# A change to a kernel

A Trainium2 kernel in raw Bass. Each change is traced through the code before it is run; then its result is given, and at the end why.

## The inputs

From the reference program:

~~~python
kernel_name = 'mk_vit_tower_d1_tok_img2048_r4_9c4b92'
~~~

The reference program's inputs, by name, type and shape:

~~~text
x: float32 [16, 192, 64, 2]
L0_tok_log_dt: float32 [192]
L0_tok_B_ri: float32 [192, 64, 2]
L0_tok_inv_A_real: float32 [192, 64]
L0_tok_A_imag: float32 [192, 64]
L0_attn_qk_w: float32 [512, 512]
L0_attn_vg_w: float32 [1024, 512]
L0_attn_o_w: float32 [512, 512]
L0_attn_a_w: float32 [16, 512]
L0_attn_b_w: float32 [16, 512]
L0_attn_b_bias: float32 [16]
L0_attn_beta_bias: float32 [16]
L0_attn_A_log: float32 [16]
L0_attn_dt_bias: float32 [16]
L0_attn_q_conv_w: float32 [256, 1, 4]
L0_attn_k_conv_w: float32 [256, 1, 4]
L0_attn_v_conv_w: float32 [512, 1, 4]
L0_ffn_gate_up_packed: int32 [2816, 64]
L0_ffn_gate_up_scales: float16 [4, 2816]
L0_ffn_down_packed: int32 [512, 176]
L0_ffn_down_scales: float16 [11, 512]
~~~

## The kernel

This version passes the check below. Parts that the changes do not touch are left out, as marked.

~~~python
import math
from contextlib import ExitStack
import concourse.bass as bass
from concourse import mybir
F32 = mybir.dt.float32
F16 = mybir.dt.float16
I32 = mybir.dt.int32
ALU = mybir.AluOpType
ACT = mybir.ActivationFunctionType
X = mybir.AxisListType.X
P = 128
B = 16
T = 192
C = 512
N = 64
H = 16
DK = 16
DV = 32
TC = 16
NCH = T // TC
TOK = TC * B
TT = P // B
NT = TOK // P
KC = C // P
TAPS = 4
HIST = (TAPS - 1) * B
QKV = 2 * H * DK + H * DV
NM = QKV // P
ROW = 2 * DK + DV + 2
FF = 1408
KF = FF // P
G = 128
NA, NB1, NB0 = KC, 8, 16
NJ = NA + NB1 + NB0
TWO_PI_INV = float(1.0 / (2.0 * math.pi))
ROUND = 1.5 * 2.0 ** 23
C1 = 6.28125
C2 = float(2.0 * math.pi - C1)
PI_SAFE = 3.1415925
EPS_LN = 1e-5
LN2_HIGH = 0.693359375
LN2_LOW = math.log(2.0) - LN2_HIGH
SETUP_ANGLES = 15 + 23
EPS_L2 = 1e-6
EPS_O = float(2.0 ** -23)
EPS_Y = 1e-6
NQK = 2 * H * DK
SIGN_EEM = -0x72000000
CODE_BUFFERS = 3
DECODED_AT = {(0, 0): range(2, 5), (0, 2): range(5, 7), (0, 3): range(7, 10), (0, 11): range(10, 11), (1, 1): range(11, 12), (1, 3): range(12, 13), (1, 4): range(13, 14)}
DOWN_PIECES = tuple((k, min(k + 2, KF)) for k in range(0, KF, 2))
UP_PIECES = 2 * KC
PIECES = UP_PIECES + len(DOWN_PIECES)
A_STEPS, A_TABLES = 24, 14
B_STEPS = 42
OUT_PARTS = ((0, 8), (8, 13), (13, TC))
OUT_DONE = 16 * 2 * len(OUT_PARTS)
GATE_BANKS = (2, 0)
C_STEPS = 19
R_STEPS = 10 * TC
CODE_SCALE = 2.0 ** 14
def program(nc, ins, out):
    ctx = ExitStack()
    def sb(name, shape, dt=F32):
        return ctx.enter_context(nc.sbuf_tensor(name, shape, dt))
    def sem(name):
        return ctx.enter_context(nc.semaphore(name))
    with ctx:
        ident = sb("ident", [P, P])
        jvec = sb("jvec", [P, NJ])
        turn = sb("turn", [P, 2, NJ])
        offs = sb("offs", [P, 2, NJ])
        sgn = sb("sgn", [P, 4])
        shift = sb("shift", [P, 1], I32)
        theta, rho, u1, u2 = (sb(n, [P, T]) for n in ("theta", "rho", "u1", "u2"))
# ... lines 76 to 89 left out
        ps = ctx.enter_context(nc.psum_tensor("ps", [P, 8, 512], F32))
        words = 21300
        arena = sb("arena", [P, words])
        def carve(start=0):
            at = [start]
            def take(*shape):
                size = math.prod(shape)
                a = arena[:, at[0]:at[0] + size]
                at[0] += size
                assert at[0] <= words, at[0]
                if len(shape) == 2:
                    a = a.rearrange("p (a b) -> p a b", b=shape[1])
                if len(shape) == 3:
                    a = a.rearrange("p (a b c) -> p a b c", b=shape[1], c=shape[2])
                return a
            take.at = at
            return take
        take = carve()
        cc = take(14, T)
        exps = take(2 * T + H)
        expw = [take(2 * T + H) for _ in range(3)]
        take = carve()
        ang, mag = take(TC, NJ), take(TC, NJ)
        tab = take(2, TC, NJ)
        f = take(3, TC, NA)
        lft, lft2 = take(TC, NA, B), take(TC * NA * B)
        rgt = take(TC, NB1, NB0)
        rgt2 = lft2.rearrange("p (t a b) -> p t a b", a=NB1, b=NB0)
        lft2 = lft2.rearrange("p (t a c) -> p t a c", a=NA, c=B)
        ab_end = take.at[0]
        take = carve()
        cv = take(NM, TOK)
        pk = take(NT, H, ROW)
        xn = take(NT, C)
        sq = xn
        gt = take(NT, C)
        take = carve(max(ab_end, take.at[0]))
        x1, x2 = take(TC, B), take(TC, B)
        htok = take(NT, C)
        xT = take(KC, TOK)
        whole = [xT.rearrange("p k n -> p (k n)")[:, v * TC * NJ:(v + 1) * TC * NJ].rearrange("p (t j) -> p t j", j=NJ) for v in range(2)]
        rgt3 = xT.rearrange("p k n -> p (k n)").rearrange("p (t a b) -> p t a b", a=NB1, b=NB0)
        hT = xT.rearrange("p k (t c) -> p k t c", c=B)
        rp = take(2, TC, ROW)
        ro = take(2, TC, DV)
        prod, prodq = (take(2 * DV * DK).rearrange("p (g v d) -> p g v d", g=2, d=DK) for _ in range(2))
        mem, delta, nbd = take(2, DV), take(2, DV), take(2, TC)
        codes_start = take.at[0]
        on, oT = take(NT, C), take(KC, TOK)
        x2n, x2T = on, oT
        squares = oT.rearrange("p k n -> p (k n)").rearrange("p (j n) -> p j n", j=NT)
        res = take(NT, C)
        sg = take(2, TOK)
        hid = take(KF, TOK)
        gtc = hid[:, 0:4, :].rearrange("p (j a) n -> p j (a n)", j=NT)
        take = carve(codes_start)
        codes = [take(FF).bitcast(I32) for _ in range(CODE_BUFFERS)]
        scales = [take(FF // 2).bitcast(F16) for _ in range(CODE_BUFFERS)]
        const_in, weights_in, dve_setup, act_setup, unpacked, decoded = (sem(n) for n in "const_in weights_in dve_setup act_setup unpacked decoded".split())
        codes_in = [sem("codes_in%d" % b) for b in range(CODE_BUFFERS)]
        x_in, a_dve, a_ang, a_trig, a_ops, a_pool, a_rgt, a_h, a_hT, a_tok, a_htok = (sem("a_" + n) for n in "x dve ang trig ops pool rgt h hT tok htok".split())
        b_dve, b_stats, b_rstd, b_scale, b_xn, b_xTp, b_xT = (sem("b_" + n) for n in "dve stats rstd scale xn xTp xT".split())
        b_qkv, b_cb, b_conv, b_silu, b_g, b_gt, b_ab = (sem("b_" + n) for n in "qkv cb conv silu g gt ab".split())
        b_z, b_e, b_one, b_ln, b_dec, b_exp, b_tr, b_pk, b_ss, b_rn, b_rows = (sem("b_" + n) for n in "z e one ln dec exp tr pk ss rn rows".split())
        b_pkout, b_hout, b_gout = sem("b_pkout"), sem("b_hout"), sem("b_gout")
        r_in, r_in2, r_prep, r_dve, r_pool, r_out = (sem("r_" + n) for n in "in in2 prep dve pool out".split())
        c_oin, c_hin, c_gin, c_sq, c_dve, c_ms, c_rn, c_yo, c_unit, c_on, c_oTp, c_oT = (sem("c_" + n) for n in "oin hin gin sq dve ms rn yo unit on oTp oT".split())
        c_att, c_stats, c_rstd, c_scale, c_x2, c_x2p, c_x2T = (sem("c_" + n) for n in "att stats rstd scale x2 x2p x2T".split())
        c_gu, c_sg, c_hid, c_down, c_sy, c_var, c_ry, c_res, c_out = (sem("c_" + n) for n in "gu sg hid down sy var ry res out".split())
        pkd = nc.dram_tensor("pk_scratch", (T, B * H, ROW), F32, kind="Internal").ap()
        od = nc.dram_tensor("o_scratch", (T, B * H, DV), F32, kind="Internal").ap()
        hd = nc.dram_tensor("h_scratch", (T * B, C), F32, kind="Internal").ap()
        gd = nc.dram_tensor("g_scratch", (T * B, C), F32, kind="Internal").ap()
        block = ctx.enter_context(nc.Block())
        N_CONST = 8 + 1 + 4 + 7
        def chunks(eng, body):
            for i in range(3):
                body(i, i if i < NCH else None, i - 1 if i >= 1 else None, i - 2 if i >= 2 else None)
            with eng.Fori(3, NCH) as i:
                body(i, i, i - 1, i - 2)
            for i in (NCH, NCH + 1):
                body(i, None, i - 1 if i == NCH else None, i - 2)
        def factors_right(half):
            full = [P, TT, NB1, NB0]
            ts = slice(half * TT, half * TT + TT)
            return ([tab[:, v, ts, NA:NA + NB1].unsqueeze(3).to_broadcast(full) for v in range(2)],
                    [tab[:, v, ts, NA + NB1:NJ].unsqueeze(2).to_broadcast(full) for v in range(2)])
        @block.sync
        def _(sp):
            for half in (slice(0, N), slice(N, P)):
                sp.dma_start(theta[half, :], ins["aim"]).then_inc(const_in, 16)
                sp.dma_start(exps[half, T:2 * T], ins["ainv"]).then_inc(const_in, 16)
                sp.dma_start(cc[half, 0, :], ins["br"]).then_inc(const_in, 16)
                sp.dma_start(cc[half, 1, :], ins["bi"]).then_inc(const_in, 16)
            def spread(dst, src, n):
                sp.dma_start(dst, src.rearrange("(o n) -> o n", o=1).to_broadcast([P, n])).then_inc(const_in, 16)
            spread(exps[:, 0:T], ins["log_dt"], T)
            spread(exps[:, 2 * T:2 * T + H], ins["A_log"], H)
            for q, name in enumerate(("dt_bias", "b_bias", "beta_bias")):
                spread(brow[:, q, :], ins[name], H)
            for dst, name in ((ident[:], "k_ident"), (jvec[:], "k_jvec"), (turn[:], "k_turn"), (offs[:], "k_offs"),
                              (sgn[:], "k_sgn"), (shift[:], "k_shift"), (taps[:], "taps")):
                sp.dma_start(dst, ins[name]).then_inc(const_in, 16)
            def load_codes(b, at, width, words, scale_row):
                sp.dma_start(codes[b][:, at:at + width], words.unsqueeze(1).to_broadcast([16, 8, width])).then_inc(codes_in[b], 16)
                sp.dma_start(scales[b][:, at:at + width], scale_row.to_broadcast([P, width])).then_inc(codes_in[b], 16)
            def load_piece(q):
                b = q % CODE_BUFFERS
                if q < UP_PIECES:
                    g, cols = q // 2, slice(q % 2 * FF, q % 2 * FF + FF)
                    load_codes(b, 0, FF, ins["gup"][16 * g:16 * g + 16, cols], ins["gus"][g:g + 1, cols])
                else:
                    k0, k1 = DOWN_PIECES[q - UP_PIECES]
                    for k in range(k0, k1):
                        load_codes(b, C * (k - k0), C, ins["dnp"][16 * k:16 * k + 16, :], ins["dns"][k:k + 1, :])
            for q in range(CODE_BUFFERS):
                load_piece(q)
            for dst, name in ((wqkv, "wqkv"), (wg, "wg"), (wab, "wab"), (wo, "wo")):
                sp.dma_start(dst[:], ins[name].rearrange("(k p) n -> p k n", p=P)).then_inc(weights_in, 16)
            def body(i, ab_, r, c):
                def outputs_out(x, part):
                    t0, t1 = OUT_PARTS[part]
                    sp.wait_ge(r_pool, 5 * TC * x + 5 * t1)
                    for g in range(2):
                        sp.dma_start(od[bass.ds(x * TC + t0, t1 - t0), g * P:g * P + P, :].rearrange("t q v -> q t v"),
                                     ro[:, g, t0:t1]).then_inc(r_out, 16)
                def rows_in(x, half, landed):
                    for g in range(2):
                        sp.dma_start(rp[:, g, half * TT:half * TT + TT], pkd[bass.ds(x * TC + half * TT, TT), g * P:g * P + P, :].rearrange("t q x -> q t x")).then_inc(landed, 16)
                def tile_rows(x, j):
                    return bass.ds(x * TOK + j * P, P)
                if ab_ is not None:
                    sp.wait_ge(a_ops, ab_)
                    for half in (slice(0, N), slice(N, P)):
                        sp.dma_start(x1[half], ins["xr"][:, bass.ds(ab_ * TC, TC), :]).then_inc(x_in, 16)
                        sp.dma_start(x2[half], ins["xi"][:, bass.ds(ab_ * TC, TC), :]).then_inc(x_in, 16)
                if isinstance(i, int) and i == 0:
                    for q in range(CODE_BUFFERS, PIECES):
# ... lines 228 to 233 left out
                if c is not None:
                    sp.wait_ge(c_sy, NT * c)
                    sp.wait_ge(r_out, OUT_DONE * c + OUT_DONE)
                    for j in range(NT):
                        sp.dma_start(on[:, j, :], od[bass.ds(c * TC + j * TT, TT)].rearrange("t (b h) v -> (t b) (h v)", b=B)).then_inc(c_oin, 16)
                if r is not None:
                    rows_in(r, 1, r_in2)
# ... lines 241 to 248 left out
                if ab_ is not None:
                    for j in range(NT):
                        sp.wait_ge(a_htok, NT * ab_ + j + 1)
                        sp.dma_start(hd[tile_rows(ab_, j), :], htok[:, j, :]).then_inc(b_hout, 16)
                if r is not None:
                    outputs_out(r, 0)
                    outputs_out(r, 1)
                def rows_out():
                    for j in range(NT):
                        sp.wait_ge(b_rows, NT * ab_ + j + 1)
                        sp.dma_start(pkd[bass.ds(ab_ * TC + j * TT, TT)].rearrange("t (b h) x -> (t b) (h x)", b=B),
                                     pk[:, j].rearrange("p h x -> p (h x)")).then_inc(b_pkout, 16)
                if ab_ is not None:
                    rows_out()
                    sp.wait_ge(b_pkout, 16 * NT * ab_ + 16 * NT)
                    rows_in(ab_, 0, r_in)
                    for j in range(NT):
# ... lines 266 to 273 left out
            chunks(sp, body)
            sp.wait_ge(c_out, 16 * TC * NCH)
            sp.wait_ge(b_hout, 16 * NT * NCH)
            sp.wait_ge(b_gout, 16 * NT * NCH)
            sp.wait_ge(b_pkout, 16 * NT * NCH)
            sp.wait_ge(r_out, OUT_DONE * NCH)
        @block.vector
        def _(dve):
            n = [0]
            def step(i):
                n[0] += 1
                i.then_inc(dve_setup, 1)
                dve.wait_ge(dve_setup, n[0])
# ... lines 287 to 361 left out
            def decode_piece(q):
                b = q % CODE_BUFFERS
                if q < UP_PIECES:
                    dst, width = wgu[:, q // 2, q % 2 * FF:q % 2 * FF + FF], FF
                    loads[b] += 2
                else:
                    k0, k1 = DOWN_PIECES[q - UP_PIECES]
                    dst, width = wflat[:, k0 * C:k1 * C], (k1 - k0) * C
                    loads[b] += 2 * (k1 - k0)
                code, value = codes[b][:, 0:width], codes[b].bitcast(F16)[:, 1:2 * width:2]
                dve.wait_ge(codes_in[b], 16 * loads[b])
                dve.tensor_scalar(code, code, shift[:, 0:1], 3, ALU.logical_shift_left, ALU.arith_shift_right).then_inc(unpacked, 1)
                dve.wait_ge(unpacked, 2 * q + 1)
                dve.tensor_scalar(code, code, SIGN_EEM, None, ALU.bitwise_and).then_inc(unpacked, 1)
                dve.wait_ge(unpacked, 2 * q + 2)
                dve.scalar_tensor_tensor(dst, value, CODE_SCALE, scales[b][:, 0:width], ALU.mult, ALU.mult).then_inc(decoded, 1)
            def body(i, ab_, r, c):
                count = {}
                def chain(s, x, per):
                    count[s] = [0, per]
                    def step(i, open_=0):
                        count[s][0] += 1
                        i.then_inc(s, 1)
                        dve.wait_ge(s, x * per + count[s][0] - open_)
                    return step
                def newton(step, y, v, tmp, made=None):
                    step(dve.tensor_tensor(tmp, y, y, ALU.mult))
                    step(dve.tensor_tensor(tmp, tmp, v, ALU.mult))
                    step(dve.tensor_scalar(tmp, tmp, -0.5, 1.5, ALU.mult, ALU.add))
                    if made is None:
                        step(dve.tensor_tensor(y, y, tmp, ALU.mult))
                    else:
                        dve.tensor_tensor(y, y, tmp, ALU.mult).then_inc(made, 1)
                def stats(step, stat, src, made):
                    for j in range(NT):
                        step(dve.bn_stats(stat[:, 6 * j:6 * j + 6], src[:, j, :]))
                    for j in range(NT):
                        dve.memset(stat[:, 31:32], 0.0)
                        step(dve.bn_aggr(stat[:, 12 + 2 * j:14 + 2 * j], stat[:, 6 * j:6 * j + 6]))
                    dve.tensor_scalar(stat[:, 16:18], stat[:, 13:16:2], EPS_LN, None, ALU.add).then_inc(made, 1)
                def scales_of(step, stat, rstd, x, made):
                    dve.wait_ge(rstd, 2 * x + 2)
                    newton(step, stat[:, 18:20], stat[:, 16:18], stat[:, 20:22])
                    dve.scalar_tensor_tensor(stat[:, 22:24], stat[:, 12:15:2], -1.0, stat[:, 18:20], ALU.mult, ALU.mult).then_inc(made, 1)
                if ab_ is not None:
                    a_step = chain(a_dve, ab_, A_STEPS)
                    b_step = chain(b_dve, ab_, B_STEPS)
                    tcs = bass.ds(ab_ * TC, TC)
                def over_j(a):
                    return a[:, tcs].unsqueeze(2).to_broadcast([P, TC, NJ])
                def over_t(a):
                    return a.unsqueeze(1).to_broadcast([P, TC, NJ])
                def over_a(a):
                    return a[:, tcs].unsqueeze(2).to_broadcast([P, TC, NA])
                def a_angles():
                    dve.wait_ge(b_pkout, 16 * NT * ab_)
                    dve.wait_ge(b_g, NT * ab_)
                    dve.wait_ge(b_tr, NT * ab_)
                    a_step(dve.tensor_tensor(ang, over_j(theta), over_t(jvec[:]), ALU.mult))
                    a_step(dve.tensor_tensor(mag, over_j(rho), over_t(jvec[:]), ALU.mult), 1)
                    a_step(dve.scalar_tensor_tensor(whole[0], ang, TWO_PI_INV, over_t(turn[:, 0, :]), ALU.mult, ALU.add), 1)
                    a_step(dve.scalar_tensor_tensor(whole[1], ang, TWO_PI_INV, over_t(turn[:, 1, :]), ALU.mult, ALU.add), 1)
                    for v in range(2):
                        a_step(dve.tensor_scalar(whole[v], whole[v], ROUND, -ROUND, ALU.add, ALU.add), 1)
                    for v in range(2):
                        a_step(dve.scalar_tensor_tensor(tab[:, v], whole[v], -C1, ang, ALU.mult, ALU.add), 1)
                    for v in range(2):
                        a_step(dve.scalar_tensor_tensor(tab[:, v], whole[v], -C2, tab[:, v], ALU.mult, ALU.add), 1)
                    for v in range(2):
                        a_step(dve.tensor_tensor(tab[:, v], tab[:, v], over_t(offs[:, v, :]), ALU.add), 1 - v)
                    dve.tensor_scalar(tab, tab, PI_SAFE, -PI_SAFE, ALU.min, ALU.max).then_inc(a_ang, 1)
                def a_left():
                    dve.wait_ge(a_trig, 2 * ab_ + 2)
                    for v in range(2):
                        a_step(dve.tensor_tensor(tab[:, v], tab[:, v], mag, ALU.mult), 1 - v)
                    ea, eb = tab[:, 0, :, 0:NA], tab[:, 1, :, 0:NA]
                    full = [P, TC, NA, B]
                    a_step(dve.tensor_tensor(f[:, 0], over_a(u1), ea, ALU.mult), 1)
                    a_step(dve.tensor_tensor(f[:, 2], over_a(u2), eb, ALU.mult))
                    a_step(dve.tensor_tensor(f[:, 0], f[:, 0], f[:, 2], ALU.add), 1)
                    a_step(dve.tensor_tensor(f[:, 1], over_a(u2), ea, ALU.mult), 1)
                    a_step(dve.tensor_tensor(f[:, 2], over_a(u1), eb, ALU.mult), 1)
                    dve.wait_ge(x_in, 64 * ab_ + 64)
                    a_step(dve.tensor_tensor(lft, x1.unsqueeze(2).to_broadcast(full), f[:, 0].unsqueeze(3).to_broadcast(full), ALU.mult), 1)
                    a_step(dve.tensor_tensor(f[:, 1], f[:, 1], f[:, 2], ALU.subtract))
                    a_step(dve.tensor_tensor(lft2, x2.unsqueeze(2).to_broadcast(full), f[:, 1].unsqueeze(3).to_broadcast(full), ALU.mult))
                    dve.tensor_tensor(lft, lft, lft2, ALU.add).then_inc(a_ops, 1)
                def a_right():
                    dve.wait_ge(a_ops, ab_ + 1)
                    dve.wait_ge(b_gout, 16 * NT * ab_)
                    pl, ql = factors_right(1)
                    a_step(dve.tensor_tensor(rgt[:, TT:TC], pl[0], ql[0], ALU.mult))
                    a_step(dve.tensor_tensor(rgt2, pl[1], ql[1], ALU.mult))
                    dve.tensor_tensor(rgt[:, TT:TC], rgt[:, TT:TC], rgt2, ALU.add).then_inc(a_rgt, 1)
                def b_norm():
                    dve.wait_ge(a_htok, NT * ab_ + NT)
                    stats(b_step, bstat, htok, b_stats)
                def b_norm_end():
                    scales_of(b_step, bstat, b_rstd, ab_, b_scale)
# ... lines 461 to 473 left out
                def b_gates():
                    dve.wait_ge(b_ab, ab_ + 1)
                    bias = brow[:, 0:2, :].rearrange("p a h -> p (a h)").unsqueeze(1).to_broadcast([P, NT, 2 * H])
                    b_step(dve.tensor_tensor(z, ps[:, 2, 0:NT * 2 * H].rearrange("p (j x) -> p j x", j=NT), bias, ALU.add))
                    b_step(dve.scalar_tensor_tensor(w[:, :, 0:H], za, -1.0, za, ALU.mult, ALU.min))
                    dve.tensor_scalar(w[:, :, H:2 * H], zb, -1.0, None, ALU.mult).then_inc(b_z, 1)
                def b_gates_mid():
                    dve.wait_ge(b_e, ab_ + 1)
                    b_step(dve.tensor_scalar(e, e, 1.0, None, ALU.add))
                    dve.reciprocal(w[:, :, H:2 * H], e[:, :, H:2 * H]).then_inc(b_one, 1)
                def b_gates_end():
                    dve.wait_ge(b_ln, ab_ + 1)
                    b_step(dve.scalar_tensor_tensor(za, za, 0.0, w[:, :, 0:H], ALU.max, ALU.add))
                    dve.tensor_tensor(za, za, brow[:, 3, :].unsqueeze(1).to_broadcast([P, NT, H]), ALU.mult).then_inc(b_dec, 1)
                def b_lengths():
                    dve.wait_ge(b_pk, 4 * NT * ab_ + 4 * NT)
                    for j in range(NT):
                        b_step(dve.tensor_reduce(e[:, j, :], sq[:, j, :].rearrange("p (h d) -> p h d", d=DK), X, ALU.add))
                    dve.tensor_scalar(e, e, EPS_L2, None, ALU.add).then_inc(b_ss, 1)
                def b_rows_end():
                    dve.wait_ge(b_rn, 2 * ab_ + 2)
                    y = sq[:, 0, 0:NT * 2 * H].rearrange("p (j x) -> p j x", j=NT)
                    ytmp = sq[:, 1, 0:NT * 2 * H].rearrange("p (j x) -> p j x", j=NT)
                    newton(b_step, y, e, ytmp)
                    yq = y.rearrange("p j (h a) -> p j h a", a=2)
                    b_step(dve.tensor_scalar(yq[:, :, :, 0], yq[:, :, :, 0], float(DK) ** -0.5, None, ALU.mult))
                    for j in range(NT):
                        for a in range(2):
                            b_step(dve.tensor_tensor(pk[:, j, :, a * DK:a * DK + DK], pk[:, j, :, a * DK:a * DK + DK],
                                                     yq[:, j, :, a].unsqueeze(2).to_broadcast([P, H, DK]), ALU.mult))
                        b_step(dve.tensor_scalar(pk[:, j, :, 64], w[:, j, H:2 * H], 2.0, None, ALU.mult))
                        dve.wait_ge(b_exp, ab_ + 1)
                        dve.tensor_copy(pk[:, j, :, 65], za[:, j, :]).then_inc(b_rows, 1)
# ... lines 507 to 509 left out
                def c_lengths():
                    for j in range(NT):
                        dve.wait_ge(c_sq, NT * c + j + 1)
                        c_step(dve.tensor_reduce(ms[:, j, :], squares[:, j, :].rearrange("p (h v) -> p h v", v=DV), X, ALU.add))
                    dve.tensor_scalar(ms, ms, 1.0 / DV, EPS_O, ALU.mult, ALU.add).then_inc(c_ms, 1)
                def c_scaled():
                    dve.wait_ge(c_rn, 2 * c + 2)
                    newton(c_step, yo, ms, otmp, c_yo)
                def c_residual():
                    dve.wait_ge(c_hin, 16 * NT * c + 16 * NT)
                    for j in range(NT):
                        dve.wait_ge(c_att, NT * c + j + 1)
                        c_step(dve.tensor_tensor(res[:, j, :], res[:, j, :], ps[:, 5 + j, :], ALU.add))
                    stats(c_step, cstat, res, c_stats)
                def c_norm_end():
                    scales_of(c_step, cstat, c_rstd, c, c_scale)
                def c_hidden(ms_):
                    for m in ms_:
                        dve.wait_ge(c_sg, KF * c + m + 1)
                        dve.tensor_tensor(hid[:, m, :], sg[:, m % 2, :], ps[:, 3 + m % 4, TOK:2 * TOK], ALU.mult).then_inc(c_hid, 1)
                ys = cstat[:, 24:26]
                def c_result_begin():
                    dve.wait_ge(c_sy, NT * c + NT)
                    dve.tensor_scalar(ys, ys, 1.0 / C, EPS_Y, ALU.mult, ALU.add).then_inc(c_var, 1)
                def c_result():
                    dve.wait_ge(c_ry, 2 * c + 2)
                    newton(c_step, cstat[:, 26:28], ys, cstat[:, 28:30])
                    for j in range(NT):
                        dve.scalar_tensor_tensor(res[:, j, :], ps[:, (7, 3)[j], :], cstat[:, 26 + j:27 + j], res[:, j, :],
                                                 ALU.mult, ALU.add).then_inc(c_res, 1)
# ... lines 540 to 543 left out
                def r_start(half):
                    ts = slice(half * TT, half * TT + TT)
                    dve.wait_ge((r_in, r_in2)[half], 32 * r + 32)
                    dve.scalar_tensor_tensor(nbd[:, :, ts], beta[:, :, ts], -1.0, dec[:, :, ts], ALU.mult, ALU.mult).then_inc(r_prep, 1)
                    for g in range(2):
                        dve.tensor_tensor(vb[:, g, ts], vb[:, g, ts], beta[:, g, ts].unsqueeze(2).to_broadcast([P, TT, DV]), ALU.mult).then_inc(r_prep, 1)
                def r_token(t):
                    old, new = state[:, t % 2], state[:, (t + 1) % 2]
                    full = [P, DV, DK]
                    k = 10 * t
                    kt = [rp[:, g, t, DK:2 * DK].unsqueeze(1).to_broadcast(full) for g in range(2)]
                    for g in range(2):
                        dve.wait_ge(r_dve, at + k - 1 + g if t > 0 else at)
                        dve.tensor_tensor(prod[:, g], old[:, g].rearrange("p (v d) -> p v d", d=DK), kt[g], ALU.mult).then_inc(r_dve, 1)
                    for g in range(2):
                        dve.wait_ge(r_dve, at + k + 1 + g)
                        dve.tensor_reduce(mem[:, g], prod[:, g], X, ALU.add).then_inc(r_dve, 1)
                    if t % TT == 0:
                        dve.wait_ge(r_prep, 3 * NT * r + 3 * (t // TT) + 3)
                    for g in range(2):
                        dve.wait_ge(r_dve, at + k + 3 + g)
                        dve.scalar_tensor_tensor(delta[:, g], mem[:, g], nbd[:, g, t:t + 1], vb[:, g, t], ALU.mult, ALU.add).then_inc(r_dve, 1)
                    for g in range(2):
                        dve.wait_ge(r_dve, at + k + 5 + g)
                        dve.tensor_tensor(prod[:, g], delta[:, g].unsqueeze(2).to_broadcast(full), kt[g], ALU.mult).then_inc(r_dve, 1)
                    if t >= 2:
                        dve.wait_ge(r_pool, 5 * TC * r + 5 * t - 9)
                    else:
                        dve.wait_ge(r_pool, 5 * TC * r)
                    for g in range(2):
                        dve.wait_ge(r_dve, at + k + 7 + g)
                        dve.scalar_tensor_tensor(new[:, g], old[:, g], dec[:, g, t:t + 1], prod[:, g].rearrange("p v d -> p (v d)"), ALU.mult, ALU.add).then_inc(r_dve, 1)
                first = isinstance(i, int) and i == 0
                if ab_ is not None:
                    a_angles()
                if first:
                    decode_piece(0)
                    decode_piece(1)
                for t in range(TC):
                    if r is not None:
                        if t % TT == 0:
                            r_start(t // TT)
                        r_token(t)
                    if t == 0:
                        if ab_ is not None:
                            a_left()
                        if c is not None:
                            c_lengths()
                        if ab_ is not None:
                            a_right()
                        if c is not None:
                            c_scaled()
                    if ab_ is not None:
                        if t == 2:
                            b_norm()
# ... lines 599 to 609 left out
                    if ab_ is not None:
# ... lines 611 to 613 left out
                            b_gates_mid()
                        if t == 12:
                            b_gates_end()
                        if t == 13:
                            b_lengths()
                        if t == 14:
                            b_rows_end()
                    for q in DECODED_AT.get((i, t), ()) if isinstance(i, int) else ():
                        decode_piece(q)
                if c is not None:
                    c_result_begin()
                    c_result()
                for s, (k, per) in count.items():
                    assert k == per, (s, k, per)
            chunks(dve, body)
        @block.gpsimd
        def _(pool):
            def body(i, ab_, r, c):
                full = [P, 2, DV, DK]
                if ab_ is not None:
                    pool.wait_ge(a_dve, A_STEPS * ab_ + A_TABLES)
                    pl, ql = factors_right(0)
                    pool.tensor_tensor(rgt[:, 0:TT], pl[0], ql[0], ALU.mult).then_inc(a_pool, 1)
                    pool.tensor_tensor(rgt3, pl[1], ql[1], ALU.mult).then_inc(a_pool, 1)
                    pool.wait_ge(a_pool, 2 * ab_ + 2)
                    pool.tensor_tensor(rgt[:, 0:TT], rgt[:, 0:TT], rgt3, ALU.add).then_inc(a_rgt, 1)
                for t in range(TC):
                    if r is not None:
                        at = 5 * TC * r + 5 * t
                        if t == 0:
                            pool.wait_ge(r_out, OUT_DONE * r)
                        pool.wait_ge(r_dve, R_STEPS * r + 10 * (t + 1))
                        pool.wait_ge(r_pool, at)
                        new4 = state[:, (t + 1) % 2].rearrange("p g (v d) -> p g v d", d=DK)
                        pool.tensor_tensor(prodq, new4, rp[:, :, t, 0:DK].unsqueeze(2).to_broadcast(full), ALU.mult).then_inc(r_pool, 1)
                        for q, width in enumerate((8, 4, 2, 1)):
                            pool.wait_ge(r_pool, at + q + 1)
                            dst = prodq[:, :, :, 0:width] if width > 1 else ro[:, :, t].unsqueeze(3)
                            pool.tensor_tensor(dst, prodq[:, :, :, 0:width], prodq[:, :, :, width:2 * width], ALU.add).then_inc(r_pool, 1)
                    if c is not None and t == 0:
                        pool.wait_ge(c_yo, c + 1)
                        for j in range(NT):
                            o3 = on[:, j, :].rearrange("p (h v) -> p h v", v=DV)
                            pool.tensor_tensor(o3, o3, ob[:, 1, j, :].unsqueeze(2).to_broadcast([P, H, DV]), ALU.mult).then_inc(c_unit, 1)
                        pool.wait_ge(c_gin, 16 * NT * c + 16 * NT)
                        for j in range(NT):
                            pool.wait_ge(c_unit, NT * c + j + 1)
                            pool.tensor_tensor(on[:, j, :], on[:, j, :], gtc[:, j, :], ALU.mult).then_inc(c_on, 1)
            chunks(pool, body)
        @block.scalar
        def _(act):
            act.wait_ge(const_in, 16 * N_CONST)
            act.wait_ge(dve_setup, SETUP_ANGLES)
            act.activation(cc[:, 5, :], cc[:, 5, :], ACT.Sin).then_inc(act_setup, 1)
            act.activation(cc[:, 6, :], cc[:, 6, :], ACT.Sin).then_inc(act_setup, 1)
            def body(i, ab_, r, c):
                def rsqrt(dst, src, ready_, x, made):
                    act.wait_ge(ready_, x + 1)
                    act.activation(dst, src, ACT.Ln).then_inc(made, 1)
                    act.wait_ge(made, 2 * x + 1)
                    act.activation(dst, dst, ACT.Exp, scale=-0.5).then_inc(made, 1)
                def evacuate(dst, bank, filled, x, done, count=NT):
                    for j in range(count):
                        act.wait_ge(filled, count * x + j + 1)
                        act.activation(dst[:, :, j * P:j * P + P], ps[:, bank + j, :].rearrange("p (k n) -> p k n", n=P), ACT.Copy).then_inc(done, 1)
                def normalized(dst, src, stat, scaled, x, done):
                    act.wait_ge(scaled, x + 1)
                    for j in range(NT):
                        act.activation(dst[:, j, :], src[:, j, :], ACT.Identity, scale=stat[:, 18 + j:19 + j], bias=stat[:, 22 + j:23 + j]).then_inc(done, 1)
                def convolution_in(ms):
                    for m in ms:
                        act.wait_ge(b_qkv, NM * ab_ + m + 1)
                        act.activation(cb[:, m, HIST:HIST + TOK], ps[:, m % 3, 0:TOK], ACT.Copy).then_inc(b_cb, 1)
                        act.wait_ge(b_cb, 2 * NM * ab_ + 2 * m + 1)
                        act.activation(cv[:, m, :], cb[:, m, 0:TOK], ACT.Copy, scale=taps[:, m, 0:1]).then_inc(b_cb, 1)
                def convolution_out(ms):
                    for m in ms:
                        act.wait_ge(b_conv, NM * ab_ + m + 1)
                        act.activation(cv[:, m, :], cv[:, m, :], ACT.Silu).then_inc(b_silu, 1)
                def gate(ms):
                    for m in ms:
                        act.wait_ge(c_gu, KF * c + m + 1)
                        act.wait_ge(c_hid, KF * c + max(m - 1, 0))
                        act.activation(sg[:, m % 2, :], ps[:, 3 + m % 4, 0:TOK], ACT.Silu).then_inc(c_sg, 1)
                if ab_ is not None:
                    act.wait_ge(a_ang, ab_ + 1)
                    act.activation(mag, mag, ACT.Exp).then_inc(a_trig, 1)
                    act.activation(tab, tab, ACT.Sin).then_inc(a_trig, 1)
                if c is not None:
                    for j in range(NT):
                        act.wait_ge(c_oin, 16 * NT * c + 16 * NT)
                        act.activation(squares[:, j, :], on[:, j, :], ACT.Square).then_inc(c_sq, 1)
                    rsqrt(ob[:, 1], ob[:, 0], c_ms, c, c_rn)
                if ab_ is not None:
                    for j in range(NT):
                        act.wait_ge(a_h, NT * ab_ + j + 1)
                        src = ps[:, j, :].rearrange("p (t a c) -> p t a c", a=NA, c=B)
                        act.activation(hT[:, :, j * TT:j * TT + TT, :].rearrange("p a t c -> p t a c"), src, ACT.Copy).then_inc(a_hT, 1)
                    for j in range(NT):
                        act.wait_ge(a_tok, NT * ab_ + j + 1)
                        act.wait_ge(b_hout, 16 * NT * ab_)
                        act.activation(htok[:, j, :], ps[:, j, :], ACT.Copy).then_inc(a_htok, 1)
                if c is not None:
                    evacuate(oT, 3, c_oTp, c, c_oT)
                if ab_ is not None:
                    rsqrt(bstat[:, 18:20], bstat[:, 16:18], b_stats, ab_, b_rstd)
                    normalized(xn, htok, bstat, b_scale, ab_, b_xn)
                    evacuate(xT, 0, b_xTp, ab_, b_xT)
                if c is not None:
# ... lines 723 to 746 left out
                if ab_ is not None:
                    convolution_out(range(6, NM))
                    act.wait_ge(b_z, ab_ + 1)
                    act.activation(ab[:, 2], ab[:, 1], ACT.Exp).then_inc(b_e, 1)
                if c is not None:
                    gate(range(8, KF))
                if ab_ is not None:
                    act.wait_ge(b_one, ab_ + 1)
                    act.activation(ab[:, 1, :, 0:H], ab[:, 2, :, 0:H], ACT.Ln).then_inc(b_ln, 1)
                    for j in range(NT):
                        act.wait_ge(b_tr, NT * ab_ + j + 1)
                        qk = ps[:, 0, :].rearrange("p (a h d) -> p a h d", a=2, d=DK)
                        at = 4 * NT * ab_ + 4 * j
# ... lines 760 to 764 left out
                    act.wait_ge(b_dec, ab_ + 1)
                    act.activation(ab[:, 0, :, 0:H], ab[:, 0, :, 0:H], ACT.Exp).then_inc(b_exp, 1)
                    y = sq[:, 0, 0:NT * 2 * H].rearrange("p (j x) -> p j x", j=NT)
                    rsqrt(y, ab[:, 2], b_ss, ab_, b_rn)
                if c is not None:
                    for j in range(NT):
                        act.wait_ge(c_down, NT * c + j + 1)
                        act.activation(on[:, j, :], ps[:, (7, 3)[j], :], ACT.Square, accum_out=cstat[:, 24 + j:25 + j]).then_inc(c_sy, 1)
                    rsqrt(cstat[:, 26:28], cstat[:, 24:26], c_var, c, c_ry)
                if ab_ is not None:
                    for j in range(NT):
                        act.wait_ge(b_g, NT * ab_ + j + 1)
                        act.activation(gt[:, j, :], ps[:, GATE_BANKS[j], :], ACT.Silu).then_inc(b_gt, 1)
            chunks(act, body)
        @block.tensor
        def _(pe):
            pe.wait_ge(const_in, 16 * N_CONST)
            pe.wait_ge(weights_in, 16 * 4)
            def transposed(bank, src, pieces, done):
                for k in range(pieces):
                    mm = pe.transpose(ps[:, bank, k * P:k * P + P], src(k), ident[:])
                if done is not None:
                    mm.then_inc(done, 1)
            def product(dst, left, right, pieces, done):
                for k in range(pieces):
                    mm = pe.matmul(dst, left(k), right(k), start=(k == 0), stop=(k == pieces - 1))
                if done is not None:
                    mm.then_inc(done, 1)
            def body(i, ab_, r, c):
                def a_mixer():
                    pe.wait_ge(a_ops, ab_ + 1)
                    pe.wait_ge(a_rgt, NT * ab_ + NT)
                    pe.wait_ge(b_gt, NT * ab_)
                    pe.wait_ge(b_xT, NT * ab_)
                    for t in range(TC):
                        mm = pe.matmul(ps[:, t // TT, (t % TT) * 64:(t % TT) * 64 + 64],
                                       rgt[:, t].rearrange("p a b -> p (a b)"),
                                       lft[:, t].rearrange("p a b -> p (a b)"), start=True, stop=True)
                        if t % TT == TT - 1:
                            mm.then_inc(a_h, 1)
                    pe.wait_ge(a_hT, NT * ab_ + NT)
                    for j in range(NT):
                        transposed(j, lambda k: hT[:, k, j * TT:j * TT + TT, :].rearrange("p t c -> p (t c)"), KC, a_tok)
                def b_turn():
                    pe.wait_ge(a_htok, NT * ab_ + NT)
                    for j in range(NT):
                        pe.wait_ge(b_xn, NT * ab_ + j + 1)
                        transposed(j, lambda k: xn[:, j, k * P:k * P + P], KC, b_xTp)
                    pe.wait_ge(b_xT, NT * ab_ + NT)
                def b_qkv_of(ms):
                    for m in ms:
                        if m >= 3:
                            pe.wait_ge(b_cb, 2 * NM * ab_ + 2 * m - 5)
                        product(ps[:, m % 3, 0:TOK], lambda k: wqkv[:, k, m * P:m * P + P], lambda k: xT[:, k, :], KC, b_qkv)
                def b_gates():
                    pe.wait_ge(b_cb, 2 * NM * ab_ + 2 * NM)
                    for j in range(NT):
                        for k in range(KC):
                            mm = pe.matmul(ps[:, 2, j * 2 * H:(j + 1) * 2 * H], xT[:, k, j * P:j * P + P], wab[:, k, :], start=(k == 0), stop=(k == KC - 1))
                    mm.then_inc(b_ab, 1)
                def b_gate_rows(j):
                    product(ps[:, GATE_BANKS[j], :], lambda k: xT[:, k, j * P:j * P + P], lambda k: wg[:, k, :], KC, b_g)
                def b_rows_of(j):
                    if j == 0:
                        pe.wait_ge(b_silu, NM * ab_ + NM)
                    pe.wait_ge(b_pk, 4 * NT * ab_ + 4 * j)
                    transposed(0, lambda k: cv[:, k, j * P:j * P + P], 4, None)
                    transposed(1, lambda k: cv[:, 4 + k, j * P:j * P + P], 4, b_tr)
                def c_attention():
                    for j in range(NT):
                        pe.wait_ge(c_on, NT * c + j + 1)
                        pe.wait_ge(c_res, NT * c)
                        transposed(3 + j, lambda k: on[:, j, k * P:k * P + P], KC, c_oTp)
                    pe.wait_ge(c_oT, NT * c + NT)
                    for j in range(NT):
                        product(ps[:, 5 + j, :], lambda k: oT[:, k, j * P:j * P + P], lambda k: wo[:, k, :], KC, c_att)
                def c_turn():
                    for j in range(NT):
                        pe.wait_ge(c_x2, NT * c + j + 1)
                        transposed(3 + j, lambda k: x2n[:, j, k * P:k * P + P], KC, c_x2p)
# ... lines 845 to 852 left out
                def c_down_of():
                    pe.wait_ge(c_hid, KF * c + KF)
                    for j in range(NT):
                        product(ps[:, (7, 3)[j], :], lambda k: hid[:, k, j * P:j * P + P], lambda k: wdn[:, k, :], KF, c_down)
# ... lines 857 to 894 left out
_OUT = (B, T, C)
def kernel(**inputs):
# ... lines 897 to 914 left out
    turn = np.zeros((P, 2, NJ), np.float32)
# ... lines 916 to 922 left out
    host.update(k_ident=np.eye(P, dtype=np.float32), k_jvec=np.tile(j, (P, 1)), k_turn=turn,
# ... lines 924 to 926 left out
    aps = {k: nc.dram_tensor("in_" + k, v.shape, mybir.dt.from_np(v.dtype), kind="ExternalInput").ap() for k, v in host.items()}
    o = nc.dram_tensor("out_0", _OUT, F32, kind="ExternalOutput").ap()
# ... lines 929 to 932 left out
~~~

## The check

Each version is built for the chip and then run in the instruction-level simulator with its race detector on. The run must end, and the outputs must be finite and agree with the reference within bounds. A version can fail by a data race, a semaphore race, a deadlock, NaN or inf, wrong values, a read of memory that it has not written, or a refusal by the build. The simulator fills memory that was never written with NaN and refuses most reads of bytes that still belong to an earlier tile.

## Change 1, to the kernel above

~~~diff
--- before.py
+++ after.py
@@ -51,7 +51,8 @@
 DOWN_PIECES = tuple((k, min(k + 2, KF)) for k in range(0, KF, 2))
 UP_PIECES = 2 * KC
 PIECES = UP_PIECES + len(DOWN_PIECES)
-A_STEPS, A_TABLES = 24, 14
+ANGLE_STEPS = 12
+A_STEPS, A_TABLES = 12, 2
 B_STEPS = 42
 OUT_PARTS = ((0, 8), (8, 13), (13, TC))
 OUT_DONE = 16 * 2 * len(OUT_PARTS)
@@ -122,12 +123,12 @@
         pk = take(NT, H, ROW)
         xn = take(NT, C)
         sq = xn
+        whole = [xn.rearrange("p j n -> p (j n)")[:, v * TC * NJ:(v + 1) * TC * NJ].rearrange("p (t j) -> p t j", j=NJ) for v in range(2)]
         gt = take(NT, C)
         take = carve(max(ab_end, take.at[0]))
         x1, x2 = take(TC, B), take(TC, B)
         htok = take(NT, C)
         xT = take(KC, TOK)
-        whole = [xT.rearrange("p k n -> p (k n)")[:, v * TC * NJ:(v + 1) * TC * NJ].rearrange("p (t j) -> p t j", j=NJ) for v in range(2)]
         rgt3 = xT.rearrange("p k n -> p (k n)").rearrange("p (t a b) -> p t a b", a=NB1, b=NB0)
         hT = xT.rearrange("p k (t c) -> p k t c", c=B)
         rp = take(2, TC, ROW)
@@ -147,7 +148,7 @@
         scales = [take(FF // 2).bitcast(F16) for _ in range(CODE_BUFFERS)]
         const_in, weights_in, dve_setup, act_setup, unpacked, decoded = (sem(n) for n in "const_in weights_in dve_setup act_setup unpacked decoded".split())
         codes_in = [sem("codes_in%d" % b) for b in range(CODE_BUFFERS)]
-        x_in, a_dve, a_ang, a_trig, a_ops, a_pool, a_rgt, a_h, a_hT, a_tok, a_htok = (sem("a_" + n) for n in "x dve ang trig ops pool rgt h hT tok htok".split())
+        x_in, a_angle_steps, a_dve, a_ang, a_trig, a_ops, a_pool, a_rgt, a_h, a_hT, a_tok, a_htok = (sem("a_" + n) for n in "x angle_steps dve ang trig ops pool rgt h hT tok htok".split())
         b_dve, b_stats, b_rstd, b_scale, b_xn, b_xTp, b_xT = (sem("b_" + n) for n in "dve stats rstd scale xn xTp xT".split())
         b_qkv, b_cb, b_conv, b_silu, b_g, b_gt, b_ab = (sem("b_" + n) for n in "qkv cb conv silu g gt ab".split())
         b_z, b_e, b_one, b_ln, b_dec, b_exp, b_tr, b_pk, b_ss, b_rn, b_rows = (sem("b_" + n) for n in "z e one ln dec exp tr pk ss rn rows".split())
@@ -164,11 +165,12 @@
         N_CONST = 8 + 1 + 4 + 7
         def chunks(eng, body):
             for i in range(3):
-                body(i, i if i < NCH else None, i - 1 if i >= 1 else None, i - 2 if i >= 2 else None)
-            with eng.Fori(3, NCH) as i:
-                body(i, i, i - 1, i - 2)
+                body(i, i, i - 1 if i >= 1 else None, i - 2 if i >= 2 else None, i + 1)
+            with eng.Fori(3, NCH - 1) as i:
+                body(i, i, i - 1, i - 2, i + 1)
+            body(NCH - 1, NCH - 1, NCH - 2, NCH - 3, None)
             for i in (NCH, NCH + 1):
-                body(i, None, i - 1 if i == NCH else None, i - 2)
+                body(i, None, i - 1 if i == NCH else None, i - 2, None)
         def factors_right(half):
             full = [P, TT, NB1, NB0]
             ts = slice(half * TT, half * TT + TT)
@@ -206,7 +208,7 @@
                 load_piece(q)
             for dst, name in ((wqkv, "wqkv"), (wg, "wg"), (wab, "wab"), (wo, "wo")):
                 sp.dma_start(dst[:], ins[name].rearrange("(k p) n -> p k n", p=P)).then_inc(weights_in, 16)
-            def body(i, ab_, r, c):
+            def body(i, ab_, r, c, ahead):
                 def outputs_out(x, part):
                     t0, t1 = OUT_PARTS[part]
                     sp.wait_ge(r_pool, 5 * TC * x + 5 * t1)
@@ -375,7 +377,34 @@
                 dve.tensor_scalar(code, code, SIGN_EEM, None, ALU.bitwise_and).then_inc(unpacked, 1)
                 dve.wait_ge(unpacked, 2 * q + 2)
                 dve.scalar_tensor_tensor(dst, value, CODE_SCALE, scales[b][:, 0:width], ALU.mult, ALU.mult).then_inc(decoded, 1)
-            def body(i, ab_, r, c):
+            def a_angles(x):
+                tcs = bass.ds(x * TC, TC)
+                count = [0]
+                def over_j(a):
+                    return a[:, tcs].unsqueeze(2).to_broadcast([P, TC, NJ])
+                def over_t(a):
+                    return a.unsqueeze(1).to_broadcast([P, TC, NJ])
+                def a_step(i, open_=0):
+                    count[0] += 1
+                    i.then_inc(a_angle_steps, 1)
+                    dve.wait_ge(a_angle_steps, ANGLE_STEPS * x + count[0] - open_)
+                dve.wait_ge(b_tr, NT * x)
+                a_step(dve.tensor_tensor(ang, over_j(theta), over_t(jvec[:]), ALU.mult))
+                a_step(dve.tensor_tensor(mag, over_j(rho), over_t(jvec[:]), ALU.mult), 1)
+                a_step(dve.scalar_tensor_tensor(whole[0], ang, TWO_PI_INV, over_t(turn[:, 0, :]), ALU.mult, ALU.add), 1)
+                a_step(dve.scalar_tensor_tensor(whole[1], ang, TWO_PI_INV, over_t(turn[:, 1, :]), ALU.mult, ALU.add), 1)
+                for v in range(2):
+                    a_step(dve.tensor_scalar(whole[v], whole[v], ROUND, -ROUND, ALU.add, ALU.add), 1)
+                for v in range(2):
+                    a_step(dve.scalar_tensor_tensor(tab[:, v], whole[v], -C1, ang, ALU.mult, ALU.add), 1)
+                for v in range(2):
+                    a_step(dve.scalar_tensor_tensor(tab[:, v], whole[v], -C2, tab[:, v], ALU.mult, ALU.add), 1)
+                for v in range(2):
+                    a_step(dve.tensor_tensor(tab[:, v], tab[:, v], over_t(offs[:, v, :]), ALU.add), 1 - v)
+                dve.tensor_scalar(tab, tab, PI_SAFE, -PI_SAFE, ALU.min, ALU.max).then_inc(a_ang, 1)
+                assert count[0] == ANGLE_STEPS
+            a_angles(0)
+            def body(i, ab_, r, c, ahead):
                 count = {}
                 def chain(s, x, per):
                     count[s] = [0, per]
@@ -407,31 +436,11 @@
                     a_step = chain(a_dve, ab_, A_STEPS)
                     b_step = chain(b_dve, ab_, B_STEPS)
                     tcs = bass.ds(ab_ * TC, TC)
-                def over_j(a):
-                    return a[:, tcs].unsqueeze(2).to_broadcast([P, TC, NJ])
-                def over_t(a):
-                    return a.unsqueeze(1).to_broadcast([P, TC, NJ])
                 def over_a(a):
                     return a[:, tcs].unsqueeze(2).to_broadcast([P, TC, NA])
-                def a_angles():
-                    dve.wait_ge(b_pkout, 16 * NT * ab_)
-                    dve.wait_ge(b_g, NT * ab_)
-                    dve.wait_ge(b_tr, NT * ab_)
-                    a_step(dve.tensor_tensor(ang, over_j(theta), over_t(jvec[:]), ALU.mult))
-                    a_step(dve.tensor_tensor(mag, over_j(rho), over_t(jvec[:]), ALU.mult), 1)
-                    a_step(dve.scalar_tensor_tensor(whole[0], ang, TWO_PI_INV, over_t(turn[:, 0, :]), ALU.mult, ALU.add), 1)
-                    a_step(dve.scalar_tensor_tensor(whole[1], ang, TWO_PI_INV, over_t(turn[:, 1, :]), ALU.mult, ALU.add), 1)
-                    for v in range(2):
-                        a_step(dve.tensor_scalar(whole[v], whole[v], ROUND, -ROUND, ALU.add, ALU.add), 1)
-                    for v in range(2):
-                        a_step(dve.scalar_tensor_tensor(tab[:, v], whole[v], -C1, ang, ALU.mult, ALU.add), 1)
-                    for v in range(2):
-                        a_step(dve.scalar_tensor_tensor(tab[:, v], whole[v], -C2, tab[:, v], ALU.mult, ALU.add), 1)
-                    for v in range(2):
-                        a_step(dve.tensor_tensor(tab[:, v], tab[:, v], over_t(offs[:, v, :]), ALU.add), 1 - v)
-                    dve.tensor_scalar(tab, tab, PI_SAFE, -PI_SAFE, ALU.min, ALU.max).then_inc(a_ang, 1)
                 def a_left():
                     dve.wait_ge(a_trig, 2 * ab_ + 2)
+                    dve.wait_ge(b_pkout, 16 * NT * ab_)
                     for v in range(2):
                         a_step(dve.tensor_tensor(tab[:, v], tab[:, v], mag, ALU.mult), 1 - v)
                     ea, eb = tab[:, 0, :, 0:NA], tab[:, 1, :, 0:NA]
@@ -575,7 +584,7 @@
                         dve.scalar_tensor_tensor(new[:, g], old[:, g], dec[:, g, t:t + 1], prod[:, g].rearrange("p v d -> p (v d)"), ALU.mult, ALU.add).then_inc(r_dve, 1)
                 first = isinstance(i, int) and i == 0
                 if ab_ is not None:
-                    a_angles()
+                    a_left()
                 if first:
                     decode_piece(0)
                     decode_piece(1)
@@ -585,8 +594,6 @@
                             r_start(t // TT)
                         r_token(t)
                     if t == 0:
-                        if ab_ is not None:
-                            a_left()
                         if c is not None:
                             c_lengths()
                         if ab_ is not None:
@@ -620,6 +627,8 @@
                             b_rows_end()
                     for q in DECODED_AT.get((i, t), ()) if isinstance(i, int) else ():
                         decode_piece(q)
+                if ahead is not None:
+                    a_angles(ahead)
                 if c is not None:
                     c_result_begin()
                     c_result()
@@ -628,10 +637,11 @@
             chunks(dve, body)
         @block.gpsimd
         def _(pool):
-            def body(i, ab_, r, c):
+            def body(i, ab_, r, c, ahead):
                 full = [P, 2, DV, DK]
                 if ab_ is not None:
                     pool.wait_ge(a_dve, A_STEPS * ab_ + A_TABLES)
+                    pool.wait_ge(b_g, NT * ab_)
                     pl, ql = factors_right(0)
                     pool.tensor_tensor(rgt[:, 0:TT], pl[0], ql[0], ALU.mult).then_inc(a_pool, 1)
                     pool.tensor_tensor(rgt3, pl[1], ql[1], ALU.mult).then_inc(a_pool, 1)
@@ -666,7 +676,12 @@
             act.wait_ge(dve_setup, SETUP_ANGLES)
             act.activation(cc[:, 5, :], cc[:, 5, :], ACT.Sin).then_inc(act_setup, 1)
             act.activation(cc[:, 6, :], cc[:, 6, :], ACT.Sin).then_inc(act_setup, 1)
-            def body(i, ab_, r, c):
+            def a_trig_of(x):
+                act.wait_ge(a_ang, x + 1)
+                act.activation(mag, mag, ACT.Exp).then_inc(a_trig, 1)
+                act.activation(tab, tab, ACT.Sin).then_inc(a_trig, 1)
+            a_trig_of(0)
+            def body(i, ab_, r, c, ahead):
                 def rsqrt(dst, src, ready_, x, made):
                     act.wait_ge(ready_, x + 1)
                     act.activation(dst, src, ACT.Ln).then_inc(made, 1)
@@ -695,10 +710,6 @@
                         act.wait_ge(c_gu, KF * c + m + 1)
                         act.wait_ge(c_hid, KF * c + max(m - 1, 0))
                         act.activation(sg[:, m % 2, :], ps[:, 3 + m % 4, 0:TOK], ACT.Silu).then_inc(c_sg, 1)
-                if ab_ is not None:
-                    act.wait_ge(a_ang, ab_ + 1)
-                    act.activation(mag, mag, ACT.Exp).then_inc(a_trig, 1)
-                    act.activation(tab, tab, ACT.Sin).then_inc(a_trig, 1)
                 if c is not None:
                     for j in range(NT):
                         act.wait_ge(c_oin, 16 * NT * c + 16 * NT)
@@ -775,6 +786,8 @@
                     for j in range(NT):
                         act.wait_ge(b_g, NT * ab_ + j + 1)
                         act.activation(gt[:, j, :], ps[:, GATE_BANKS[j], :], ACT.Silu).then_inc(b_gt, 1)
+                if ahead is not None:
+                    a_trig_of(ahead)
             chunks(act, body)
         @block.tensor
         def _(pe):
@@ -790,7 +803,7 @@
                     mm = pe.matmul(dst, left(k), right(k), start=(k == 0), stop=(k == pieces - 1))
                 if done is not None:
                     mm.then_inc(done, 1)
-            def body(i, ab_, r, c):
+            def body(i, ab_, r, c, ahead):
                 def a_mixer():
                     pe.wait_ge(a_ops, ab_ + 1)
                     pe.wait_ge(a_rgt, NT * ab_ + NT)
~~~

### Trace

1. Hunks in order.
 - Constants: `ANGLE_STEPS = 12`, `A_STEPS, A_TABLES = 12, 2`.
 - `whole` moves from `xT` to `xn`.
 - New semaphore `a_angle_steps`.
 - `chunks` passes a fifth argument. It peels chunk 11 off the loop, which becomes `Fori(3, NCH - 1)`.
 - The SP, Pool and PE bodies take `ahead`. Pool also gains `pool.wait_ge(b_g, NT * ab_)`.
 - DVE: `a_angles(x)` is hoisted, called once with 0 and then near each body's end with `ahead`. It keeps the `b_tr` wait and drops `b_pkout` and `b_g`. `a_left` gains the `b_pkout` wait and runs before `r_token(0)`.
 - ACT: `a_trig_of(0)` precedes the loop, and `a_trig_of(ahead)` ends each body.

2. Arena addresses in words. First view: `cc` 0-2688, `exps` 2688-3088, `expw` 3088-3488, 3488-3888, 3888-4288. Second view: `ang` 0-448, `mag` 448-896, `tab` 896-1792, `f` 1792-1984, `lft` 1984-3008, `lft2` 3008-4032, `rgt` 4032-6080. Third view: `cv` 0-2048, `pk` 2048-4160, `xn` 4160-5184, `gt` 5184-6208. Then `x1`, `x2` 6208-6720, `htok` 6720-7744, `xT` 7744-8768. `whole` takes 2 x 16 x 28 = 896 words, now at 4160-5056, inside the 1024 of `xn`. No sizes grow.

3. Step counts. In `a_angles`: ang 1, mag 2, whole 3 and 4, round 5 and 6, C1 7 and 8, C2 9 and 10, offs 11 and 12. The assert on 12 holds. In `a_left`: table products 1 and 2, five `f` steps to 7, `lft` 8, subtract 9, `lft2` 10. `a_right` adds 11 and 12, so `A_STEPS` is 12. Pool's wait becomes 12x+2, which is the second table product, as 24x+14 was before. The end-of-body assert also holds.

4. Open waits inside `a_angles`. Step 3 is issued after a wait for 12x+1, so `ang` is finished. Step 5 reads `whole[0]` after a wait for 12x+3; step 6 reads `whole[1]` after 12x+4. Step 9 follows a wait for 7, step 10 for 8, step 11 for 9+1-1 = 9 (it reads `tab[:, 0]`, made by 9), and step 12 for 10. Step 12 waits in full, so the clamp sees both halves. ScalarE and VectorE queues are strict FIFO in the Trainium skill's PSUM page, and all these increments come from one engine, so each count names one instruction.

5. Trips. i = 0, 1, 2 pass `ahead` 1, 2, 3. The loop i = 3..10 passes 4..11. Body 11 passes None, as do 12 and 13. With the call for 0, the angle sets are 0..11, once each. `a_ang` reaches x+1 and `a_trig` 2x+2 for each. The last table slice is `ds(11*16, 16)`, ending at 192 = T. `i + 1` in the loop is the same kind of expression as `i - 1`. Chunk 11 is now a Python integer, but `DECODED_AT` has keys only for 0 and 1, and `first` tests for 0. All five engines' bodies are printed with the new signature.

6. Does `a_angles(ahead)` overwrite live `cv`? It writes 0-1792. The last readers are the PE transposes in `b_rows_of`, whose last increments `b_tr`. `dve.wait_ge(b_tr, NT * x)` with x = ahead asks for both of the current chunk. DVE passed `b_pk` in `b_lengths` already, so the wait also costs nothing. `convolution_out` writes precede `b_silu`, which precedes those transposes. Closed.

7. Does `whole` in `xn` overwrite live `sq`? `y` and `ytmp` sit in `sq`. `b_rows_end` runs at t == 14 on DVE, before the call, and each product reading `yq` is a `b_step` with a full wait. ACT's writes of `y` are covered by `b_rn`, and the squares read by `b_lengths` by its `b_pk` wait. PE's reads of `xn` ended before `b_xTp`, then ACT's `b_xT`, then QKV, then `b_silu` and `b_tr`. PE's reads of `rgt` at the same words are earlier still. No open access remains.

8. Was the removed `b_pkout` needed in `a_angles`? The output DMA reads `pk` 2048-4160. The angles write 0-1792 and from 4160, which touches neither side of it. The first DVE write into `pk` words by the next chunk is `lft` at 1984-3008, after `dve.wait_ge(b_pkout, 16 * NT * ab_)` in `a_left`. Pool's `rgt[:, 0:TT]` is 4032-5056, whose first 128 words are `pk`. Pool waits for `a_dve` at 12x+2, incremented after DVE passed `b_pkout`, so the order is transitive.

9. Was the removed `b_g` needed? It guarded `xT` against `whole`, which no longer lies there. Pool's `rgt3` still does, and the new `pool.wait_ge(b_g, NT * ab_)` orders it after the gate products reading `xT`. DVE's `a_right` writes 5056-6080 over `gt` and keeps `b_gout`. For x at least 1, DVE also gets `b_g` through `a_trig`, since ACT passes `b_g` before `a_trig_of(ahead)`.

10. First chunk. `whole` now overlaps the third `expw` at 4160-4288 during `a_angles(0)`. The setup lines and `exact_exp` are left out. The printed setup `step` waits after each instruction on the same engine, and `cc` overlapped `ang`, `mag` and `tab` here before. ACT's two setup Sin calls precede its `a_trig_of(0)`. Nothing printed leaves an access of `expw` open, though the unseen lines cannot be checked.

11. Does `tab` get overwritten while Pool still reads it? Pool reads `tab` before its `a_rgt`; `a_mixer` waits for `a_rgt`, and everything up to `b_tr` follows. DVE's own `a_right` reads are stepped or earlier than the same chain.

12. ACT no longer starts a body behind DVE's full previous body, since `a_ang` now fires before `c_result`. ACT's first writes are `squares` in `oT`: PE's reads as `x2T` ended before `c_gu`, which ACT waited for in `gate`. It reads `on` after `c_oin`. `ob[:, 1]` follows `c_ms`. `oT` evacuation follows `c_oTp`, behind PE's `c_res` wait. `cstat` accumulators are written later, after `c_down`. Nothing uncovered.

13. Cycles. At a body's end ACT finishes `c_sy`, `c_ry` and `b_gt`, then waits for `a_ang`. DVE gives `a_ang` first and then waits for `c_sy` and `c_ry`; both come from earlier ACT instructions. The next `a_left` waits for `a_trig`, `b_pkout` and `x_in`. SP issues x at its body's start, needing only `a_ops` of the chunk before. In body 0, SP does not wait for a decode before x. Pool waits for two table products that DVE now issues before any token. `b_g` comes from the previous PE body. No cycle is visible in the printed lines.

14. `a_ops` is raised earlier, so `a_mixer` may start sooner on banks 0 and 1. Its `b_gt` wait comes after ACT's row copies in ACT's order, and after the bank 0 gate read. No collision opens. `a_angle_steps` brings the named semaphores to about 83, against the 256 on the core, of which some are reserved.

15. Weighing: no fault found. The riskiest new access is `whole` written into `xn` at the end of a chunk; it is closed by the full-wait `b_step` products in `b_rows_end` and by `dve.wait_ge(b_tr, NT * x)`. The remaining risk lies in left-out setup lines. The version is forecast to pass.

Verdict before the run: it passes the check (chance of passing: 88 in 100).

### Result

The version passed the check.

## Why change 1 passed

A near version failed with a data race:

~~~text
RaceCondition: Single-core race (core 0)
WRITE(arena) without proper synchronization with prior op WRITE(arena) that updates codes_in0 to 16, but this WRITE only waited on codes_in0 >= 0. The prior op is SDMA packets on HWDGE queue of SP (qSPDynamicHW) engines 0,1,2,3,4,5,6,7,8,9,10,11,12,13,14,15 (#20 on engine 0).
Prior Instruction I-72 :  SP DMACopy out=[dt.int32@arena_set+14112:[[21300, 128], [1, 1], [1, 1408]]] in=[dt.int32@in_gup_set:[[2816, 16], [0, 8], [1, 1408]]] queue=qSPDynamicHW mode=Copy oob_is_err=True cce_op=AluOpType.bypass single_packet=False ant_dge_precooked=False  update:S[codes_in0]+=16
[cut]
~~~

From that version to this one:

~~~diff
--- before.py
+++ after.py
@@ -124,4 +124,5 @@
         xn = take(NT, C)
         sq = xn
+        whole = [xn.rearrange("p j n -> p (j n)")[:, v * TC * NJ:(v + 1) * TC * NJ].rearrange("p (t j) -> p t j", j=NJ) for v in range(2)]
         gt = take(NT, C)
         take = carve(max(ab_end, take.at[0]))
@@ -138,5 +139,4 @@
         on, oT = take(NT, C), take(KC, TOK)
         x2n, x2T = on, oT
-        whole = [oT.rearrange("p k n -> p (k n)")[:, v * TC * NJ:(v + 1) * TC * NJ].rearrange("p (t j) -> p t j", j=NJ) for v in range(2)]
         squares = oT.rearrange("p k n -> p (k n)").rearrange("p (j n) -> p j n", j=NT)
         res = take(NT, C)
~~~

The place most easily broken is `a_angles(0)`. It now runs before DVE's chunk loop, and so before `decode_piece(0)` makes DVE's first printed wait on `codes_in`. SP issues `load_piece(q)` for all three code buffers near the start of its stream, with no wait for DVE before them.

By the carve sums, `codes[0]` is words 14112-15520, and the message's offset 14112 matches. `codes[1]` is 15520-16928. In the near version `whole` lay in `oT`, which starts at 15136, so its 896 words covered 15136-16032, partly in each of the two buffers. The message names DMA I-72 into `codes[0]` and a later WRITE that had waited only for `codes_in0 >= 0`. The part shown does not name that write. The two versions differ only in where `whole` lies, so it is a write into `whole`; the first one in DVE's order is the `whole[0]` product of `a_angles(0)`, whose 448 words start at 15136, inside `codes[0]`.

Here `whole` is cut from `xn`, words 4160-5056, clear of every code buffer. At a chunk's end `xn` is free: the `b_step` waits in `b_rows_end` cover `sq`, and `dve.wait_ge(b_tr, NT * x)` covers `cv` under `ang`, `mag` and `tab`.

The rule, from the message and the code: a write into bytes that an already issued DMA fills must be ordered after that DMA's completion, for example by a wait on its semaphore. The Trainium skill likewise says that only the full increment shows the data has landed.

On a chip. No chip run of this version is shown, and a pass in the simulator leaves that open.

The trace in hindsight. The forecast was right. Step 2 decided it by placing `whole` at 4160-5056, and steps 6 to 8 closed the reuse of `cv`, `xn` and `pk` at a chunk's end. The trace never set `whole` against the code buffers at 14112, the hazard that the near version hit; step 15 named the write at a chunk's end as the riskiest instead. The step counts, carve sums and 83 semaphores recount correctly. Step 10 rested on left-out setup lines for `expw`, and step 12 on the left-out PE lines that raise `c_gu`. The pass settles both doubts for the simulator.

To carry over. When scratch-using work is moved ahead of the loop, compare its addresses with every buffer whose DMA load is already issued there, and find the wait on that load's semaphore or show that the ranges are disjoint.
